# SBUF placement of the one-hot buffer `ohT` relative to the early scratch region in a windowed-attention plus top-1-expert kernel

A Trainium2 kernel in raw Bass, reviewed for correctness before it was run.

## The reference

~~~python
import numpy as np
import jax
import jax.numpy as jnp
def _softmax(x, axis=-1):
    return jax.nn.softmax(x, axis=axis)
def _gelu(x):
    return jax.nn.gelu(x, approximate=True)
def _silu(x):
    return jax.nn.silu(x)
def _sigmoid(x):
    return jax.nn.sigmoid(x)
def _layernorm(x, axis=-1, eps=1e-05):
    m = jnp.mean(x, axis=axis, keepdims=True)
    v = jnp.var(x, axis=axis, keepdims=True)
    return (x - m) / jnp.sqrt(v + eps)
def _scatter_add(tgt, idx, src, axis=0):
    return tgt.at[idx].add(src)
def _segment_sum(src, seg, n):
    return jax.ops.segment_sum(src, seg, n)
kernel_name = 'mk_seq_postln_d1_jaxref_r4_90f761'
def setup_inputs(seed: int=0):
    np.random.seed(seed)
    _w = jnp.asarray
    def _L0_attn_setup():
        import jax, jax.numpy as jnp
        import numpy as np
        NUM_HEADS = 16
        ATT_WINDOW = 128
        GLOBAL_SIZE = 64
        key = jax.random.key(seed)
        ks = jax.random.split(key, 10)
        B, S, HID = (1, 512, 256)
        w = lambda k: jax.random.normal(k, (HID, HID), jnp.float32) * 0.02
        b = lambda k: jax.random.normal(k, (HID,), jnp.float32) * 0.02
        return {'x': jax.random.normal(ks[0], (B, S, HID), jnp.float32), 'wq': w(ks[1]), 'bq': b(ks[2]), 'wk': w(ks[3]), 'bk': b(ks[4]), 'wv': w(ks[5]), 'bv': b(ks[6]), 'wo': w(ks[7]), 'bo': b(ks[8])}
    _L0_attn_in = _L0_attn_setup()
    def _L0_ffn_setup():
        import jax, jax.numpy as jnp
        import numpy as np
        B, T, D, E, H = (8, 512, 256, 8, 64)
        LN_EPS = 1e-05
        key = jax.random.key(seed)
        ks = jax.random.split(key, 4)
        return {'x': jax.random.normal(ks[0], (B, T, D), dtype=jnp.float32), 'Wg': jax.random.normal(ks[1], (E, D), dtype=jnp.float32) * 0.02, 'ln_scale': jnp.ones((E, D), dtype=jnp.float32), 'ln_bias': jnp.zeros((E, D), dtype=jnp.float32), 'W1': jax.random.normal(ks[2], (E, D, H), dtype=jnp.float32) * 0.02, 'b1': jnp.zeros((E, H), dtype=jnp.float32), 'W2': jax.random.normal(ks[3], (E, H, D), dtype=jnp.float32) * 0.02, 'b2': jnp.zeros((E, D), dtype=jnp.float32)}
    _L0_ffn_in = _L0_ffn_setup()
    _d = {'L0_attn_x': _L0_attn_in['x'], 'L0_attn_wq': _L0_attn_in['wq'], 'L0_attn_bq': _L0_attn_in['bq'], 'L0_attn_wk': _L0_attn_in['wk'], 'L0_attn_bk': _L0_attn_in['bk'], 'L0_attn_wv': _L0_attn_in['wv'], 'L0_attn_bv': _L0_attn_in['bv'], 'L0_attn_wo': _L0_attn_in['wo'], 'L0_attn_bo': _L0_attn_in['bo'], 'L0_ffn_Wg': _L0_ffn_in['Wg'], 'L0_ffn_ln_scale': _L0_ffn_in['ln_scale'], 'L0_ffn_ln_bias': _L0_ffn_in['ln_bias'], 'L0_ffn_W1': _L0_ffn_in['W1'], 'L0_ffn_b1': _L0_ffn_in['b1'], 'L0_ffn_W2': _L0_ffn_in['W2'], 'L0_ffn_b2': _L0_ffn_in['b2']}
    _x0 = _d['L0_attn_x']
    _d['L0_attn_x'] = jax.random.normal(jax.random.fold_in(jax.random.key(seed), 1), (2, 2048, 256), dtype=_x0.dtype)
    del _x0
    return _d
def reference(L0_attn_x, L0_attn_wq, L0_attn_bq, L0_attn_wk, L0_attn_bk, L0_attn_wv, L0_attn_bv, L0_attn_wo, L0_attn_bo, L0_ffn_Wg, L0_ffn_ln_scale, L0_ffn_ln_bias, L0_ffn_W1, L0_ffn_b1, L0_ffn_W2, L0_ffn_b2):
    def _L0_attn_ref(x, wq, bq, wk, bk, wv, bv, wo, bo):
        import jax, jax.numpy as jnp
        import numpy as np
        NUM_HEADS = 16
        ATT_WINDOW = 128
        GLOBAL_SIZE = 64
        B, S, HID = x.shape
        H = NUM_HEADS
        D = HID // H
        W = ATT_WINDOW
        G = GLOBAL_SIZE
        scale = D ** (-0.5)
        q = (x @ wq.T + bq).reshape(B, S, H, D)
        k = (x @ wk.T + bk).reshape(B, S, H, D)
        v = (x @ wv.T + bv).reshape(B, S, H, D)
        nW = S // W
        qw = q.reshape(B, nW, W, H, D)
        kw = k.reshape(B, nW, W, H, D)
        loc = jnp.einsum('bnihd,bnjhd->bnihj', qw, kw) * scale
        scores = jnp.zeros((B, nW, W, H, nW, W), x.dtype)
        n_idx = jnp.arange(nW)
        scores = scores.at[:, n_idx, :, :, n_idx, :].set(loc.transpose(1, 0, 2, 3, 4))
        scores = scores.reshape(B, S, H, S)
        gi = jnp.arange(0, S, S // G)
        gq = q[:, gi]
        gk = k[:, gi]
        gsc = jnp.einsum('bihd,bjhd->bihj', gq, gk) * scale
        scores = scores.at[:, gi[:, None], :, gi[None, :]].add(gsc.transpose(1, 3, 0, 2))
        attn = jax.nn.softmax(scores, axis=-1)
        out = jnp.einsum('bihj,bjhd->bihd', attn, v).reshape(B, S, HID)
        return out @ wo.T + bo
    def _L0_ffn_ref(x, Wg, ln_scale, ln_bias, W1, b1, W2, b2):
        import jax, jax.numpy as jnp
        import numpy as np
        B, T, D, E, H = (8, 512, 256, 8, 64)
        LN_EPS = 1e-05
        Bs, Ts, Ds = x.shape
        xt = x.reshape(Bs * Ts, Ds)
        logits = xt @ Wg.T
        top1 = jnp.argmax(logits, axis=-1)
        mu = jnp.mean(xt, axis=-1, keepdims=True)
        var = jnp.mean(jnp.square(xt - mu), axis=-1, keepdims=True)
        xhat = (xt - mu) * jax.lax.rsqrt(var + LN_EPS)
        n_experts = Wg.shape[0]
        def body(y, p):
            s_e, b_e, w1, bb1, w2, bb2, eid = p
            h = jax.nn.gelu((xhat * s_e + b_e) @ w1 + bb1, approximate=False)
            out = h @ w2 + bb2
            mask = (top1 == eid)[:, None].astype(out.dtype)
            return (y + mask * out, None)
        y0 = jnp.zeros_like(xt)
        y, _ = jax.lax.scan(body, y0, (ln_scale, ln_bias, W1, b1, W2, b2, jnp.arange(n_experts)))
        return y.reshape(Bs, Ts, Ds)
    x = L0_attn_x
    x = _layernorm(x + _L0_attn_ref(x, L0_attn_wq, L0_attn_bq, L0_attn_wk, L0_attn_bk, L0_attn_wv, L0_attn_bv, L0_attn_wo, L0_attn_bo), axis=-1)
    x = _layernorm(x + _L0_ffn_ref(x, L0_ffn_Wg, L0_ffn_ln_scale, L0_ffn_ln_bias, L0_ffn_W1, L0_ffn_b1, L0_ffn_W2, L0_ffn_b2), axis=-1)
    return x
_drawn_inputs = setup_inputs
def setup_inputs(seed=0):
    import zlib
    import numpy as np
    out = dict(_drawn_inputs(seed))
    spreads = {'L0_ffn_ln_scale': (1.0, 0.6),
     'L0_ffn_ln_bias': (0.0, 2.0),
     'L0_ffn_b1': (0.0, 0.8),
     'L0_ffn_b2': (0.0, 0.1)}
    factors = {'L0_attn_wq': 8.0,
     'L0_attn_bq': 8.0,
     'L0_attn_wk': 8.0,
     'L0_attn_bk': 40.745,
     'L0_attn_wv': 8.0,
     'L0_attn_bv': 4.929,
     'L0_attn_wo': 5.678,
     'L0_attn_bo': 5.328}
    for name, (base, spread) in spreads.items():
        noise = np.random.default_rng([zlib.crc32(name.encode()), seed]).standard_normal(out[name].shape)
        drawn = base * np.exp(spread * noise) if base else spread * noise
        out[name] = jnp.asarray(drawn.astype(out[name].dtype))
    for name, factor in factors.items():
        out[name] = (out[name] * factor).astype(out[name].dtype)
    return out
~~~

## The kernel before

This version failed with a data race:

~~~text
RaceCondition: Single-core race (core 0)
WRITE(w_raw) without proper synchronization with prior op WRITE(ohT) which is Pool instruction #9, but this WRITE is only synchronized with Pool instructions through #4. The current op is SDMA packets on HWDGE queue of SP (qSPDynamicHW) engines 0,1,2,3,4,5,6,7,8,9,10,11,12,13,14,15 (#1 on engine 0).
Prior Instruction I-205 :  PL Memset out=[dt.bfloat16@ohT_set:[[1024, 128], [1, 1024]]] mode=Const constant=0  update:S[pool_const]++1
Current Instruction I-53 :  SP DMACopy out=[dt.float32@w_raw_set:[[2048, 128], [256, 2], [1, 256]]] in=[dt.float32@in_L0_attn_wq_dram_set:[[256, 128], [32768, 2], [1, 256]]] queue=qSPDynamicHW mode=Copy oob_is_err=True cce_op=AluOpType.bypass single_packet=False ant_dge_precooked=True  update:S[ld_proj0]+=16
  Fi
~~~

Parts that the change does not touch are left out, as marked.

~~~python
import concourse.bass as bass
from concourse import mybir
from contextlib import ExitStack
def windowed_attention_then_top1_experts(
    nc: bass.Bass,
    x_dram: bass.AP,
    wq_dram: bass.AP,
    bq_dram: bass.AP,
    wk_dram: bass.AP,
    bk_dram: bass.AP,
    wv_dram: bass.AP,
    bv_dram: bass.AP,
    wo_dram: bass.AP,
    bo_dram: bass.AP,
    wg_dram: bass.AP,
    ln_scale_dram: bass.AP,
    ln_bias_dram: bass.AP,
    w1_dram: bass.AP,
    b1_dram: bass.AP,
    w2_dram: bass.AP,
    b2_dram: bass.AP,
    out_dram: bass.AP,
):
    fp32 = mybir.dt.float32
    bf16 = mybir.dt.bfloat16
    i32 = mybir.dt.int32
    fp32r = mybir.dt.float32r
    ALU = mybir.AluOpType
    ACT = mybir.ActivationFunctionType
    AX = mybir.AxisListType
    P = 128
    B, S, HID = x_dram.shape
    HEADS = 16
    DH = HID // HEADS
    WINDOW = 128
    GLOBALS = 64
    STRIDE = S // GLOBALS
    GPW = WINDOW // STRIDE
    NW = B * S // WINDOW
    WPB = S // WINDOW
    KC = HID // P
    QUADS = 4
    UNITS = 4
    HPU = HEADS // UNITS
    VP = 32
    VA = DH + 1
    NV = HEADS * VA
    EXW = NV + HEADS
    SCALE = float(DH) ** -0.5
    CUT = -1.0e30
    EXPERTS, _, EH = w1_dram.shape
    FC = EXPERTS * EH // P
    EPC = P // EH
    EPS = 1e-5
    TG = 4
    NG = NW // TG
    NVEC = 3 * EXPERTS + 3
    GT = TG * P
    RSQRT_SEED = float(0x5F3759DF)
    NEWTON = 3
    NEWTON_STEPS = 2 + 3 * NEWTON
    FACTOR_STEPS = 5 + 2 * NEWTON_STEPS
    ctx = ExitStack()
    with ctx:
        def sb(name, shape, dt=fp32):
            return ctx.enter_context(nc.sbuf_tensor(name, shape, dt))
        def sem(name):
            return ctx.enter_context(nc.semaphore(name))
        with ExitStack() as first:
            def early_sb(name, shape, dt=fp32):
                return first.enter_context(nc.sbuf_tensor(name, shape, dt))
            w_raw = early_sb("w_raw", [P, 4, KC, HID])
            shifted = early_sb("shifted", [P, UNITS, HPU * P])
            probs = early_sb("probs", [P, UNITS, HPU * P])
            xg = early_sb("xg", [P, HID])
            xgT = early_sb("xgT", [P, KC, P])
            cid = early_sb("cid", [P, P], i32)
            cbits = early_sb("cbits", [P, P], i32)
            cvals = early_sb("cvals", [P, P])
        ohT = sb("ohT", [P, 2, GT], bf16)
        w1_part = [sb(f"w1_part{i}", [P, KC, EXPERTS * EH], fp32r) for i in range(2)]
        xh_part = [sb(f"xh_part{i}", [P, 2, KC, GT], fp32r) for i in range(2)]
        a_part = [sb(f"a_part{i}", [P, KC, P], fp32r) for i in range(2)]
        x_part = [sb(f"x_part{i}", [P, KC, P], fp32r) for i in range(2)]
        wv_part = [sb(f"wv_part{i}", [P, KC, HID], fp32r) for i in range(2)]
        wo_part = [sb(f"wo_part{i}", [P, KC, HID], fp32r) for i in range(2)]
        rows = sb("rows", [P, NW * HID])
        wT = sb("wT", [P, 4, KC, HID])
        bv_wide = sb("bv_wide", [P, KC, P])
        out_bias = sb("out_bias", [P, HID])
        ident = sb("ident", [P, P])
        ident_b = sb("ident_b", [P, P], bf16)
        pid = sb("pid", [P, 1], i32)
        pbits = sb("pbits", [P, 4], i32)
        pvals = sb("pvals", [P, 4])
        is_glob = sb("is_glob", [P, 1])
        q_scale = sb("q_scale", [P, 2, P])
        zero_w = sb("zero_w", [P, P])
        neg_zero_w = sb("neg_zero_w", [P, P])
        cut_cols = sb("cut_cols", [P, HPU, GPW])
        zeros16 = sb("zeros16", [P, HEADS])
        g_factor = sb("g_factor", [P, P])
        mg_raw = sb("mg_raw", [P, HEADS])
        g_row = sb("g_row", [P, EXW])
        xsum = sb("xsum", [P, B, WPB // 2 * HID])
        xsumT = sb("xsumT", [P, B, KC, P])
        v_all = sb("v_all", [P, B * NV])
        with ExitStack() as attention_only:
            xs = attention_only.enter_context(nc.sbuf_tensor("xs", [P, 2, HID], fp32))
            xT = attention_only.enter_context(nc.sbuf_tensor("xT", [P, 2, KC, P], fp32))
            table = attention_only.enter_context(nc.sbuf_tensor("table", [P, NW * EXW], fp32))
            q_part = [attention_only.enter_context(nc.sbuf_tensor(f"q_part{i}", [P, 2, KC, 2, P], fp32r)) for i in range(2)]
            k_part = [attention_only.enter_context(nc.sbuf_tensor(f"k_part{i}", [P, 2, KC, QUADS, P], fp32r)) for i in range(2)]
        w2 = sb("w2", [P, FC, HID])
        hm_part = [sb(f"hm_part{i}", [P, 2, FC, GT], fp32r) for i in range(2)]
        ysum = sb("ysum", [P, 2, TG, HID])
        yout = sb("yout", [P, 2, TG, HID])
        w2_part = [sb(f"w2_part{i}", [P, FC, HID], fp32r) for i in range(2)]
        sb("rest_of_k_part", [P, 2 * HID])
        qf = sb("qf", [P, KC, 2, P])
        kf = sb("kf", [P, KC, P])
        va = sb("va", [P, 2, HEADS * VP])
        pvT = sb("pvT_t", [P, 512])
        row_max = sb("row_max_t", [P, 2, HEADS])
        guard = sb("guard_t", [P, 2, HEADS])
        dg, pg, vg = shifted, probs, va[:, 1, :]
        e_arg = sb("e_arg_t", [P, 2, 2 * HEADS])
        e_val = sb("e_val_t", [P, 2, 2 * HEADS])
        rest = sb("rest_t", [P, 2, NV])
        gl = sb("gl_t", [P, NV])
        num = sb("num_t", [P, 2, NV])
        rden = sb("rden_t", [P, 2, HEADS])
        attn = sb("attn_t", [P, 2, HID])
        aT = sb("aT_t", [P, 2, KC, P])
        biased = sb("biased_t", [P, 2, HID])
        residual = sb("residual_t", [P, 2, HID])
        bn6 = sb("bn6", [P, TG, 6])
        mean_var = sb("mean_var", [P, 2, 2])
        stats = sb("stats_t", [P, NW * 2])
        rs1 = sb("rs1", [P, NW])
        var1 = sb("var1", [P, NW])
        rs2 = sb("rs2", [P, NW])
        nt = sb("newton_t", [P, NW])
        nx = sb("newton_x", [P, NW])
        vec_rows = sb("vec_rows", [NVEC, HID])
        vecT = sb("vecT", [P, KC, NVEC])
        bq_col, bk_col, bv_col = (vecT[:, :, 3 * EXPERTS + i] for i in range(3))
        b1_rows = sb("b1_rows", [FC, P])
        w1 = sb("w1", [P, KC, EXPERTS, EH])
        b1 = sb("b1", [P, FC])
        b1s = sb("b1s", [P, FC])
        b2_f = attn[0:3 * EXPERTS, 0, :]
        b2_h = sb("b2_h", [3 * EXPERTS, 2, HID], bf16)
        b2_sel = sb("b2_sel", [P, 3])
        b2_t = [residual[0:3 * EXPERTS, 0, :], residual[0:3 * EXPERTS, 1, :], biased[0:3 * EXPERTS, 0, :]]
        b2_stack = sb("b2_stack", [P, HID], bf16)
        others_off = sb("others_off", [P, FC, P], bf16)
        rank = sb("rank", [P, EXPERTS])
        rank_i = sb("rank_i", [P, EXPERTS], i32)
        xh = sb("xh", [P, TG, HID])
        w1s = xh[:].rearrange("p t n -> p (t n)").rearrange("p (c n) -> p c n", c=KC)
        xhT = xsum[:, 0, :].rearrange("p (b c n) -> p b c n", b=2, c=KC)
        gate = sb("gate", [P, KC, VP])
        zT = sb("zT", [P, P])
        zmax = sb("zmax", [P, 2, TG])
        hit = sb("hit", [P, TG, EXPERTS])
        onehot = sb("onehot", [P, TG, 3, EXPERTS], bf16)
        hT = xsum[:, 1, :].rearrange("p (f n) -> p f n", f=FC)
        ystat = sb("ystat", [P, 2, TG, 2])
        yrs = sb("yrs", [P, 2, TG])
        yvar = sb("yvar", [P, TG])
        ytmp = sb("ytmp", [P, TG])
        scratch = nc.dram_tensor("global_sums", (P, EXW), fp32, kind="Internal").ap()
        ps = ctx.enter_context(nc.psum_tensor("ps", [P, 8, 512], fp32))
        ps_score = [ps[:, 0, :], ps[:, 1, :]]
        ps_dT = [ps[:, 2, :], ps[:, 3, :]]
        ps_xq = ps[:, 4, :]
        ps_kv = ps[:, 5, :]
        ps_rao = ps[:, 6, :]
        ps_pv = ps[:, 7, :]
        def batch_bank(b):
            return ps_dT[0] if b == 0 else ps_pv
        def group_banks(n):
            return (ps[:, 0, :], ps[:, 1, :], ps[:, 4, :]) if isinstance(n, int) and n == 0 else (ps[:, 6, :], ps[:, 6, :], ps[:, 7, :])
        def quad(u):
            return slice(32 * u, 32 * u + 32)
        def by_head(ap, u):
            return ap.rearrange("p (c q a) -> p c a q", c=KC, q=QUADS)[:, u // 2, u % 2]
        def heads_of(u):
            return [8 * (u // 2) + 2 * q + u % 2 for q in range(QUADS)]
        def keys(ap):
            return ap.rearrange("p (i j) -> p i j", j=P)
        def wide(ap):
            return ap.rearrange("p (h e) -> p h e", e=VA)
        def padded(ap):
            return ap.rearrange("p (h e) -> p h e", e=VP)
        def row(ap, w, width):
            return ap[:, bass.ds(w * width, width)]
        def need(eng, s, count):
            if not isinstance(count, int) or count > 0:
                eng.wait_ge(s, count)
        ld_xg, ld_bo, ld_gate, ld_w1, ld_w2, ld_b = (
            sem(n) for n in ("ld_xg", "ld_bo", "ld_gate", "ld_w1", "ld_w2", "ld_b"))
        ld_w = [sem(f"ld_proj{i}") for i in range(4)]
        ld_x = [sem(f"ld_x{i}") for i in range(8)]
        pool_const = sem("pool_const")
        dve_const = sem("dve_const")
        consts_ready = sem("consts_ready")
        table_zero = sem("table_zero")
        wT_in_psum = sem("wT_in_psum")
        wqk_ready = sem("wqk_ready")
        wvo_ready = sem("wvo_ready")
        wvo_high_ready = sem("wvo_high_ready")
        wvo_low_ready = sem("wvo_low_ready")
        vecT_in_psum = sem("vecT_in_psum")
        vecT_ready = sem("vecT_ready")
        xgT_in_psum = sem("xgT_in_psum")
        xgT_ready = sem("xgT_ready")
        qg_in_psum = sem("qg_in_psum")
        kg_in_psum = sem("kg_in_psum")
        vg_in_psum = sem("vg_in_psum")
        qgf_ready, qg_high_ready, qg_ready = (sem(n) for n in ("qgf_ready", "qg_high_ready", "qg_ready"))
        kgf_ready, kg_high_ready, kg_ready = (sem(n) for n in ("kgf_ready", "kg_high_ready", "kg_ready"))
        vg_ready = sem("vg_ready")
        k_zero = [sem("k_zero0"), sem("k_zero1")]
        bias_in_psum = sem("bias_in_psum")
        out_bias_ready = sem("out_bias_ready")
        b1_in_psum = sem("b1_in_psum")
        gs_in_psum = sem("gs_in_psum")
        gs_scaled = sem("gs_scaled")
        gs_max = sem("gs_max")
        gs_shifted = sem("gs_shifted")
        gT_in_psum = sem("gT_in_psum")
        g_probs = sem("g_probs")
        g_pv = sem("g_pv")
        g_pvT_ready = sem("g_pvT_ready")
        g_sums_in_psum = sem("g_sums_in_psum")
        g_sums_ready = sem("g_sums_ready")
        g_stored = sem("g_stored")
        guards_in_table = sem("guards_in_table")
        sums_in_table = sem("sums_in_table")
        pool_step = sem("pool_step")
        xsumT_in_psum = sem("xsumT_in_psum")
        xsumT_ready = sem("xsumT_ready")
        vall_in_psum = sem("vall_in_psum")
        vall_ready = sem("vall_ready")
        ffn_w_ready = sem("ffn_w_ready")
        xs_ready = [sem("xs_ready0"), sem("xs_ready1")]
        xT_in_psum = sem("xT_in_psum")
        xT_ready = sem("xT_ready")
        x_high_ready = sem("x_high_ready")
        x_low_ready = sem("x_low_ready")
        q_in_psum = sem("q_in_psum")
        qf_ready = sem("qf_ready")
        q_high_ready = sem("q_high_ready")
        q_ready = sem("q_ready")
        k_in_psum = sem("k_in_psum")
        v_in_psum = sem("v_in_psum")
        kf_ready = sem("kf_ready")
        k_high_ready = sem("k_high_ready")
        k_ready = sem("k_ready")
        v_ready = sem("v_ready")
        scores_in_psum = sem("scores_in_psum")
        max_ready = sem("max_ready")
        guard_ready = sem("guard_ready")
        shifted_ready = sem("shifted_ready")
        cut_ready = sem("cut_ready")
        dT_in_psum = sem("dT_in_psum")
        probs_ready = sem("probs_ready")
        pv_in_psum = sem("pv_in_psum")
        pvT_ready = sem("pvT_ready")
        sums_in_psum = sem("sums_in_psum")
        r_in_psum = sem("r_in_psum")
        rest_ready = sem("rest_ready")
        e_arg_ready = sem("e_arg_ready")
        e_ready = sem("e_ready")
        rest_step = sem("rest_step")
        num_ready = sem("num_ready")
        rden_ready = sem("rden_ready")
        attn_ready = sem("attn_ready")
# ... lines 281 to 322 left out
        WQ, WK, WV, WO = range(4)
        x_w = x_dram.rearrange("b (w p) d -> p (b w) d", p=P)
        block = ctx.enter_context(nc.Block())
        LOOP_A = (3, NW - 5)
        EARLY = NW - 2 * TG
# ... lines 328 to 337 left out
        LOOP_B = (2, NG - 2)
# ... lines 339 to 404 left out
        def _(pool):
# ... lines 406 to 408 left out
            pool.memset(others_off[:], 0.0).then_inc(pool_const, 1)
            pool.memset(ohT[:], 0.0).then_inc(pool_const, 1)
            pool.memset(b2_stack[:], 0.0).then_inc(pool_const, 1)
            pool.wait_ge(pool_const, 6)
# ... lines 413 to 546 left out
        def _(act):
# ... lines 548 to 608 left out
            def keep_onehot(n, p):
                need(act, y_in_psum, 4 * (n - 1))
                act.wait_ge(ohT_in_psum, n + 1)
                act.activation(ohT[0:3 * EXPERTS, p, :], group_banks(n)[2][0:3 * EXPERTS, 2 * P:2 * P + GT // 2].bitcast(bf16),
                               ACT.Copy).then_inc(ohT_ready, 1)
            def step(t, p, steady=False):
# ... lines 615 to 721 left out
        def _(dve):
# ... lines 723 to 845 left out
            ROUTE_STEPS = 5
            EARLY_SLOTS = 7
# ... lines 848 to 1118 left out
        def _(pe):
# ... lines 1120 to 1152 left out
            SPLIT = ((0, 0), (1, 0), (0, 1))
# ... lines 1154 to 1339 left out
            def step(n, p, steady=False):
                nxt, cur, prev = (live_group(n + k, steady) for k in (1, 0, -1))
                for c in range(FC):
                    if cur:
# ... lines 1344 to 1353 left out
                        if c == 0:
                            pe.wait_ge(ohT_ready, n + 1)
                        mm(ps[:, c, :], others_off[:, c, :], ohT[:, p, :], start=False, stop=True).then_inc(h_in_psum, 1)
                    if nxt and c < 2:
                        turn_rows(n + 1, c)
# ... lines 1359 to 1364 left out
                    if prev:
# ... lines 1366 to 1370 left out
                        for f in range(FC):
                            if c == 0:
                                pe.wait_ge(hm_low_ready[f // 2], 2 * (n - 1) + f % 2 + 1)
                            for i, (a, b) in enumerate(SPLIT):
                                mm(y, hm_part[a][:, 1 - p, f, c * P:(c + 1) * P], w2_part[b][:, f, :],
                                   start=(f == 0 and i == 0), stop=False)
                        mm(y, ohT[:, 1 - p, c * P:(c + 1) * P], b2_stack[:], start=False, stop=True).then_inc(y_in_psum, 1)
                        if nxt and c == 2:
                            turn_logits(n + 1)
            expert_steps(pe, step)
_INS = ['L0_attn_x', 'L0_attn_wq', 'L0_attn_bq', 'L0_attn_wk', 'L0_attn_bk', 'L0_attn_wv', 'L0_attn_bv',
        'L0_attn_wo', 'L0_attn_bo', 'L0_ffn_Wg', 'L0_ffn_ln_scale', 'L0_ffn_ln_bias', 'L0_ffn_W1', 'L0_ffn_b1',
        'L0_ffn_W2', 'L0_ffn_b2']
_OUTS = [((2, 2048, 256), 'float32')]
def kernel(**inputs):
# ... lines 1386 to 1391 left out
    for name in _INS:
        a = _np.ascontiguousarray(inputs[name])
        arrays[f"in_{name}_dram"] = a
        args.append(nc.dram_tensor(f"in_{name}_dram", a.shape, _mybir.dt.from_np(a.dtype), kind="ExternalInput").ap())
    for i, (shape, dtype) in enumerate(_OUTS):
        dt = _mybir.dt.from_np(_np.dtype(dtype))
        args.append(nc.dram_tensor(f"out_{i}_dram", shape, dt, kind="ExternalOutput").ap())
# ... lines 1399 to 1403 left out
~~~

## The change

The kernel overlays short-lived SBUF tensors with later ones by closing an inner `ExitStack` and allocating again over the freed bytes. `ohT` is zeroed by Pool at the very start and must keep its zero rows until the expert phase, so it cannot share bytes with the early tensor `w_raw`, which a DMA fills at the same time. The change allocates `ohT` before the `first` stack opens. It then owns its 2048 bytes per partition for the whole kernel, and the early tensors and their successors overlay each other behind it.

~~~diff
--- before.py
+++ after.py
@@ -65,8 +65,9 @@
         def sb(name, shape, dt=fp32):
             return ctx.enter_context(nc.sbuf_tensor(name, shape, dt))
         def sem(name):
             return ctx.enter_context(nc.semaphore(name))
+        ohT = sb("ohT", [P, 2, GT], bf16)
         with ExitStack() as first:
             def early_sb(name, shape, dt=fp32):
                 return first.enter_context(nc.sbuf_tensor(name, shape, dt))
             w_raw = early_sb("w_raw", [P, 4, KC, HID])
@@ -76,9 +77,8 @@
             xgT = early_sb("xgT", [P, KC, P])
             cid = early_sb("cid", [P, P], i32)
             cbits = early_sb("cbits", [P, P], i32)
             cvals = early_sb("cvals", [P, P])
-        ohT = sb("ohT", [P, 2, GT], bf16)
         w1_part = [sb(f"w1_part{i}", [P, KC, EXPERTS * EH], fp32r) for i in range(2)]
         xh_part = [sb(f"xh_part{i}", [P, 2, KC, GT], fp32r) for i in range(2)]
         a_part = [sb(f"a_part{i}", [P, KC, P], fp32r) for i in range(2)]
         x_part = [sb(f"x_part{i}", [P, KC, P], fp32r) for i in range(2)]
~~~

## The check

The check is the build for the chip, then a run in the instruction-level simulator with its race detector on. The run must end, and the outputs must be finite and agree with the reference within bounds. The ways it can end:

A. it passes
B. a data race: two accesses to the same memory (SBUF, PSUM or DRAM) that nothing orders, a PSUM bank conflict among them
C. a semaphore race: a wait that different increments can meet, or an increment or clear that is not ordered with a wait and can change what the wait sees
D. deadlock or hang: instructions wait on each other for ever, whether the build finds the cycle, the simulator stops, or the run times out
E. NaN or inf turns up in an output or on the way
F. wrong values: finite, but they differ from the reference by more than the check allows
G. a read of memory that was never written or still holds another tile's data, or an access out of bounds
H. the build refuses the kernel: no space, an operand or instruction that the hardware rules do not allow, or a check of the builder such as low-precision accumulation
I. the chip stops the program with an error

## The review, before the run

All offsets are bytes per partition.

**The reported race.** `ohT` is 2·512·2 = 2048 bytes. Before, it took 0..2048, the start of `w_raw`. Now it owns 0..2048, and `w_raw` starts at 2048 with no later tensor under `ohT`. The race between `pool.memset(ohT[:], 0.0)` and the `w_raw` load is closed.

**New overlays in the `first` region.**
- `w_raw` 2048..10240 is exactly the two `w1_part`.
- `shifted` and `probs` 10240..26624 are exactly the two `xh_part`.
- `xg` and `xgT` 26624..28672 are exactly the two `a_part`.
- `cid`, `cbits` and `cvals` 28672..30208 now lie under `x_part`; before, they lay under `a_part`.

`x_part` is written for an early window, so its writers must come after the last reads of `cid`, `cbits` and `cvals`. `a_part` needs the global projections to have read `xgT`. The waits are in parts not shown. The exact fit suggests a layout that was planned this way. Moderate risk.

**`ohT` in the expert phase.** ACT writes rows 0..23 after `need(act, y_in_psum, 4 * (n - 1))`. Four y increments per group make this cover groups 0..n-2, the last users of slot p. PE reads after `pe.wait_ge(ohT_ready, n + 1)`, one increment per group. The y matmul reads slot 1 - p for group n-1, already covered. Rows 24..127 keep the Pool zeros. Counts are safe.

**PSUM.** The one-hot transpose lands in columns 256..511 of bank 4 or 7 and is read through a bf16 bitcast. Per the Trainium skill's PSUM page, such a transpose overwrites and clears the accumulate bits of its bank and quadrants. It must therefore not fall inside an open group of that bank. The order is not visible. Some risk.

**The `attention_only` overlay.** The same byte count has to hold here, because `qf` follows it and is live together with `k_part`.
- Inside the stack: `xs` 2048, `xT` 2048, `table` 32·288·4 = 36864, `q_part` 2·4096, `k_part` 2·8192. The total is 65536.
- Allocated over it: `w2` 4096, `hm_part` 2·16384, `ysum` 8192, `yout` 8192, `w2_part` 2·4096. The total is 61440.
- The spacer `sb("rest_of_k_part", [P, 2 * HID])` adds 2048, reaching 63488.

The spacer is 2048 bytes short. The next line, `qf = sb("qf", [P, KC, 2, P])`, takes 63488..65536, which is `k_part1[:, 1, 1, :, :]`: the low part of k, slot 1, second chunk. The shortfall equals the size of `ohT`, so the spacer fits only if `ohT` also sits in this overlay. It does not in either version.

`qf` is an attention-phase buffer, written from the q projection and read to split q into high and low parts. `k_part1` slot 1 is zeroed (the `k_zero` semaphores), filled with the low part of k and read by PE for scores. The semaphore names treat these as separate buffers: `q_in_psum`/`qf_ready` for one, `k_zero`/`k_high_ready`/`k_ready` for the other. A `qf` writer has no reason to wait for the zeroing of `k_part1` or for PE's score reads of that slot. A next-window q projection may run before the current scores finish, so transitive ordering is unlikely.

The earlier failure stopped at the first `w_raw` load, so it could have hidden this conflict. If every pair happened to be ordered, q values would replace zeros and k residues in the score operand, giving wrong values.

**Space.** Persistent bytes are unchanged at roughly 209 KB, below the roughly 208 KiB (about 212,800 bytes) usable. The previous version already reached simulation.

**Semaphores, shapes, dtypes.** The change adds or alters none.

Least trusted: `rest_of_k_part`, with `qf` on the tail of `k_part1`. Next: `x_part` over `cid`, `cbits` and `cvals`.

A 13%, B 69%, C 2%, D 2%, E 2%, F 9%, G 1%, H 1%, I 1%.

Forecast: B.

## The result

The version read memory that it had not written, or went out of bounds.

~~~text
RuntimeError: Attempt to read data for sbuf tensor qf (id: 63) accessed memory that's potentially conflicting with
  - k_part1 (line 113, 
~~~

## The repair

A later version passed the same check. Against the failing version:

~~~diff
--- before.py
+++ after.py
@@ -110,19 +110,19 @@
             xT = attention_only.enter_context(nc.sbuf_tensor("xT", [P, 2, KC, P], fp32))
             table = attention_only.enter_context(nc.sbuf_tensor("table", [P, NW * EXW], fp32))
             q_part = [attention_only.enter_context(nc.sbuf_tensor(f"q_part{i}", [P, 2, KC, 2, P], fp32r)) for i in range(2)]
             k_part = [attention_only.enter_context(nc.sbuf_tensor(f"k_part{i}", [P, 2, KC, QUADS, P], fp32r)) for i in range(2)]
         w2 = sb("w2", [P, FC, HID])
         hm_part = [sb(f"hm_part{i}", [P, 2, FC, GT], fp32r) for i in range(2)]
         ysum = sb("ysum", [P, 2, TG, HID])
         yout = sb("yout", [P, 2, TG, HID])
         w2_part = [sb(f"w2_part{i}", [P, FC, HID], fp32r) for i in range(2)]
-        sb("rest_of_k_part", [P, 2 * HID])
+        sb("rest_of_k_part", [P, 4 * HID])
         qf = sb("qf", [P, KC, 2, P])
         kf = sb("kf", [P, KC, P])
         va = sb("va", [P, 2, HEADS * VP])
         pvT = sb("pvT_t", [P, 512])
         row_max = sb("row_max_t", [P, 2, HEADS])
         guard = sb("guard_t", [P, 2, HEADS])
         dg, pg, vg = shifted, probs, va[:, 1, :]
         e_arg = sb("e_arg_t", [P, 2, 2 * HEADS])
         e_val = sb("e_val_t", [P, 2, 2 * HEADS])
~~~

## Why

**The fault.** `qf` shares its bytes with part of `k_part1`, and both belong to the attention phase. The cause is one short spacer, `sb("rest_of_k_part", [P, 2 * HID])`.

All offsets below are bytes per partition, counted from the start of the `attention_only` region.

| Inside the stack | Size | Range |
|---|---|---|
| `xs` | 2048 | 0..2048 |
| `xT` | 2048 | 2048..4096 |
| `table` (32·288·4) | 36864 | 4096..40960 |
| `q_part0`, `q_part1` | 2·4096 | 40960..49152 |
| `k_part0` | 8192 | 49152..57344 |
| `k_part1` | 8192 | 57344..65536 |

| After the stack closes | Size | Ends at |
|---|---|---|
| `w2` | 4096 | 4096 |
| `hm_part` (two) | 2·16384 | 36864 |
| `ysum`, `yout` | 2·8192 | 53248 |
| `w2_part` (two) | 2·4096 | 61440 |
| `rest_of_k_part` (2·256·4) | 2048 | 63488 |
| `qf` (2·2·128·4) | 2048 | 65536 |

`k_part1` slot 1 starts at 61440 and its second chunk at 63488. So all of `qf` lies on `k_part1[:, 1, 1, :, :]`. `kf` starts at 65536 and is clear.

**The message.** It names a read of `qf` and, as the conflicting tensor, `k_part1 (line 113, `. Counted from the repair's hunk header, line 113 is the line that allocates `k_part`. The likely order is a write to `qf`, then a write to that part of `k_part1`, then the read of `qf`. The simulator then finds bytes that now belong to the other tensor and stops.

**The change and the fault.** Moving `ohT` did not create the overlap. Counted from the first allocated byte, `ohT` takes 0..2048 in both versions and `w1_part` follows it, so every later offset is the same. What moved are the early tensors: `w_raw` now starts at 2048, so Pool's `pool.memset(ohT[:], 0.0)` no longer meets the load of `w_raw`. That race is closed. The previous version had the same short spacer, but its run stopped at the `w_raw` load.

**The repair.** It is one line: `sb("rest_of_k_part", [P, 4 * HID])`. The spacer is now 4096 bytes and ends at 61440 + 4096 = 65536, the end of `k_part1`. `qf` starts there and shares no byte with it. This cures the fault, because the two buffers now have separate memory. It costs 2048 bytes per partition, and the passing run shows that they fit. `qf` and every SBUF tensor allocated after it move up by 2048 bytes. No semaphore, wait or instruction changes.

**What stays open.** The message is cut off, and the code that writes `qf` and `k_part1` is left out. The evidence does not say which write took the bytes (the zeroing or the split of k), in which window, or on which engine. Nor does it say whether some pair of these accesses is also unordered. The race detector reported none before the stop.

## On a chip

Probably yes: nothing shown makes the hardware keep track of which tensor owns an SBUF byte, so q could be read back as zeros or k values, or the scores could read q values from `k_part1`, and the numbers would be wrong without an error. This rests on the offsets in the code and on buffer and semaphore names that place both in the attention phase; no run shows the wrong values.

## The review in hindsight

The review named the cause and chose another letter. It summed both sides of the `attention_only` overlay, found the spacer 2048 bytes short, and placed `qf` exactly on `k_part1[:, 1, 1, :, :]`. The message confirms that pair, and the repair adds exactly the missing 2048 bytes.

The review then turned to ordering: "A `qf` writer has no reason to wait for the zeroing of `k_part1` or for PE's score reads of that slot." From this it put a race first. The evidence does not settle whether that sentence is false; the fault in the review is what it left out. It treated the overlap as only a question of ordering, with wrong values as the alternative "If every pair happened to be ordered".

It left out a third outcome. A read of `qf` after a write to the shared bytes through `k_part1` touches data that belongs to another tensor. That can stop the run whether or not the accesses are ordered. The two live names over one range, which the review had already computed, were enough to give G far more than 1%.

Its other concerns, `x_part` over `cid`, `cbits` and `cvals` and the one-hot transpose in PSUM, are not touched by the shown repair, and that version passed. Its finding that the race on `w_raw` was closed is consistent with both runs.

## What to carry to other kernels

When a closed allocation scope is overlaid by later tensors, add up the bytes on both sides and check that the first tensor meant to live beside the old ones starts at or beyond their end. A spacer written by hand needs the same sum after every move between regions. A run that stops at its first fault says nothing of overlaps reached later. Two live tensors on the same bytes can fail the check on a read of another tensor's data, as well as by a race or wrong values.
